# A change to a kernel

A Trainium2 kernel in Tile for eight cores. Each change is traced through the code before it is run; then its result is given, and at the end why.

## The inputs

From the reference program:

~~~python
kernel_name = 'mk_perceiver_d1_seqx_r2_476550'
~~~

The reference program's inputs, by name, type and shape, before any split over the cores:

~~~text
x: bfloat16 [1, 512, 512]
ctx_1024: bfloat16 [1, 8192, 512]
L0_xattn_in_proj_weight: bfloat16 [1536, 512]
L0_xattn_in_proj_bias: bfloat16 [1536]
L0_xattn_out_proj_weight: bfloat16 [512, 512]
L0_xattn_out_proj_bias: bfloat16 [512]
L0_attn_in_proj_weight: bfloat16 [1536, 512]
L0_attn_in_proj_bias: bfloat16 [1536]
L0_attn_out_proj_weight: bfloat16 [512, 512]
L0_attn_out_proj_bias: bfloat16 [512]
L0_ffn_W_gate: bfloat16 [512, 8]
L0_ffn_W_in: bfloat16 [8, 512, 2048]
L0_ffn_b_in: bfloat16 [8, 2048]
L0_ffn_W_out: bfloat16 [8, 2048, 512]
L0_ffn_b_out: bfloat16 [8, 512]
~~~

## The kernel

This version passes the check below.

~~~python
from concourse import mybir
import concourse.bass as bass
F32 = mybir.dt.float32
BF = mybir.dt.bfloat16
I32 = mybir.dt.int32
U32 = mybir.dt.uint32
AF = mybir.ActivationFunctionType
OP = mybir.AluOpType
AX = mybir.AxisListType
PSUM = bass.MemoryType.PSUM
GROUPS = [list(range(8))]
SCALE = 1.0 / float(32.0 ** 0.5)
EPS = 1e-5
BIG = 4096.0
def input_shard_spec():
    return {}
def kernel(tc, ins, outs):
    nc = tc.nc
    V, A, G, T, S = nc.vector, nc.scalar, nc.gpsimd, nc.tensor, nc.sync
    xw = ins["L0_xattn_in_proj_weight"]
    xb = ins["L0_xattn_in_proj_bias"]
    ctx = ins["ctx_1024"][0]
    x_in = ins["x"][0]
    with (
        tc.tile_pool(name="cst", bufs=1) as cst,
        tc.tile_pool(name="wk", bufs=2) as wk,
        tc.tile_pool(name="ps", bufs=1, space=PSUM) as ps,
    ):
        def psS():
            return ps.tile([128, 3, 512], F32, tag="S", name="S", bufs=2)
        def psM():
            return ps.tile([128, 512], F32, tag="M", name="M", bufs=1)
        def psMb():
            return ps.tile([128, 8, 128], BF, tag="M", name="Mb", bufs=1)
        iotaJ = cst.tile([128, 128], F32, name="iotaJ")
        G.iota(iotaJ[:], [[1, 128]], base=0, channel_multiplier=0, allow_small_or_imprecise_dtypes=True)
        iotaP = cst.tile([128, 1], F32, name="iotaP")
        G.iota(iotaP[:], [[0, 1]], base=0, channel_multiplier=1, allow_small_or_imprecise_dtypes=True)
        mhalf = cst.tile([128, 1], F32, name="mhalf")
        G.memset(mhalf[:], -0.5)
        onesb = cst.tile([128, 128], BF, name="onesb")
        V.memset(onesb[:], 1.0)
        Vaug = cst.tile([128, 8, 16, 33], BF, name="Vaug")
        G.memset(Vaug[:, :, :, 32:33], 1.0)
        pay = [cst.tile([128, 532], BF, name=f"pay{q}") for q in range(4)]
        for q in range(4):
            G.memset(pay[q][:, 528:532], 0.0)
        xs = cst.tile([128, 4, 512], BF, name="xs")
        A.dma_start(out=xs[:, 0], in_=x_in[0:128, :])
        A.dma_start(out=xs[:, 1], in_=x_in[128:256, :])
        bqk = cst.tile([128, 2, 4], BF, name="bqk")
        A.dma_start(out=bqk[:], in_=xb[0:1024].rearrange("(s c p) -> p s c", p=128, s=2), allow_slow_non_contiguous=True)
        WkT = cst.tile([128, 4, 512], BF, name="WkT")
        WqT = cst.tile([128, 4, 512], BF, name="WqT")
        WvT = cst.tile([128, 4, 512], BF, name="WvT")
        cT = cst.tile([128, 4, 1024], BF, name="cT")
        S.dma_start_transpose(WkT[:, :, 0:128], xw[512:640, :])
        pid_s = S.partition_id()
        pid_v = V.partition_id()
        S.dma_start_transpose(cT[:, :, 0:512], ctx[bass.ds(pid_s * 1024, 512), :])
        S.dma_start_transpose(WqT[:, :, 0:128], xw[0:128, :])
        S.dma_start_transpose(cT[:, :, 512:1024], ctx[bass.ds(pid_s * 1024 + 512, 512), :])
        S.dma_start_transpose(WvT[:], xw[1024:1536, :])
        S.dma_start_transpose(WkT[:, :, 128:512], xw[640:1024, :])
        S.dma_start_transpose(WqT[:, :, 128:512], xw[128:512, :])
        bv_bc = cst.tile([128, 512], BF, name="bv_bc")
        A.dma_start(out=bv_bc[:], in_=xb[1024:1536].unsqueeze(0).to_broadcast([128, 512]))
        A.dma_start(out=xs[:, 2:4], in_=x_in[256:512, :].rearrange("(t p) e -> p t e", p=128))
        WoT = cst.tile([128, 4, 512], BF, name="WoT")
        S.dma_start_transpose(WoT[:], ins["L0_xattn_out_proj_weight"][:, :])
        Wo2T = cst.tile([128, 4, 512], BF, name="Wo2T")
        S.dma_start_transpose(Wo2T[:], ins["L0_attn_out_proj_weight"][:, :])
        Wv2 = cst.tile([128, 4, 512], BF, name="Wv2")
        aw = ins["L0_attn_in_proj_weight"].rearrange("(c j t d) e -> t j d c e", t=3, d=32, j=4)[2]
        ab = ins["L0_attn_in_proj_bias"].rearrange("(c j t d) -> t j d c", t=3, d=32, j=4)[2]
        bv2 = cst.tile([128, 4], BF, name="bv2")
        for j in range(4):
            A.dma_start(out=Wv2[32 * j:32 * j + 32, :], in_=aw[j])
            A.dma_start(out=bv2[32 * j:32 * j + 32, :], in_=ab[j], allow_slow_non_contiguous=True)
        rows = cst.tile([1, 3, 512], BF, name="rows")
        A.dma_start(out=rows[:, 0], in_=ins["L0_xattn_out_proj_bias"][:].unsqueeze(0))
        A.dma_start(out=rows[:, 1], in_=ins["L0_attn_out_proj_bias"][:].unsqueeze(0))
        Wg = cst.tile([128, 4, 8], BF, name="Wg")
        A.dma_start(out=Wg[:], in_=ins["L0_ffn_W_gate"].rearrange("(c p) e -> p c e", p=128))
        S.dma_start(out=rows[:, 2], in_=ins["L0_ffn_b_out"][bass.ds(pid_s, 1), :])
        b_in = cst.tile([128, 16], BF, name="b_in")
        S.dma_start(out=b_in[:], in_=ins["L0_ffn_b_in"][bass.ds(pid_s, 1), :].rearrange("o (m p) -> p (o m)", p=128), allow_slow_non_contiguous=True)
        Win = cst.tile([128, 4, 2048], BF, name="Win")
        S.dma_start(out=Win[:], in_=ins["L0_ffn_W_in"][bass.ds(pid_s, 1)].rearrange("o (c p) m -> p (o c) m", p=128))
        Wout = cst.tile([128, 16, 512], BF, name="Wout")
        S.dma_start(out=Wout[:], in_=ins["L0_ffn_W_out"][bass.ds(pid_s, 1)].rearrange("o (m p) d -> p (o m) d", p=128))
        ident = cst.tile([128, 128], BF, name="ident")
        V.tensor_scalar(ident[:], iotaJ[:], iotaP[:], None, OP.is_equal)
        tri = cst.tile([128, 128], BF, name="tri")
        V.tensor_scalar(tri[:], iotaJ[:], iotaP[:], None, OP.is_gt)
        def rsqrt(var, n):
            v = wk.tile([128, n], F32, name="rs_v", tag=f"rs_v{n}")
            V.tensor_scalar(v[:], var, EPS, None, OP.add)
            yi = wk.tile([128, n], I32, name="rs_i", tag=f"rs_i{n}")
            V.tensor_scalar(yi[:], v[:].bitcast(I32), -0.5, float(0x5F3759DF), OP.mult, OP.add)
            y = yi[:].bitcast(F32)
            for _ in range(2):
                t = wk.tile([128, n], F32, name="rs_t", tag=f"rs_t{n}")
                if n == 1:
                    V.scalar_tensor_tensor(t[:], y, v[:], y, OP.mult, OP.mult)
                else:
                    V.tensor_tensor(t[:], y, y, OP.mult)
                    V.tensor_tensor(t[:], t[:], v[:], OP.mult)
                V.tensor_scalar(t[:], t[:], -0.5, 1.5, OP.mult, OP.add)
                y2 = wk.tile([128, n], F32, name="rs_y", tag=f"rs_y{n}", bufs=3)
                V.tensor_tensor(y2[:], y, t[:], OP.mult)
                y = y2[:]
            return y
        def layernorm(dst, src, pool=False):
            st = wk.tile([128, 6], F32, name="bn_s", bufs=4)
            V.bn_stats(st[:], src)
            mv = wk.tile([128, 2], F32, name="bn_m", bufs=4)
            V.bn_aggr(mv[:], st[:])
            if pool:
                ve = wk.tile([128, 1], F32, name="bn_e", bufs=4)
                V.tensor_scalar(ve[:], mv[:, 1:2], EPS, None, OP.add)
                rt = wk.tile([128, 1], F32, name="bn_r", bufs=4)
                G.tensor_tensor(rt[:], ve[:], mhalf[:], OP.pow)
                r = rt[:]
            else:
                r = rsqrt(mv[:, 1:2], 1)
            V.tensor_scalar(dst, src, mv[:, 0:1], r, OP.subtract, OP.mult)
        def transpose4(src, name, eng=None):
            pt = psMb()
            for c in range(4):
                T.transpose(pt[:, c], src[:, c * 128:(c + 1) * 128], ident[:])
            dst = wk.tile([128, 4, 128], BF, name=name)
            V.tensor_copy(dst[:], pt[:, 0:4])
            return dst
        xnT = cst.tile([128, 4, 512], BF, name="xnT")
        KT = cst.tile([128, 4, 1024], BF, name="KT")
        QT = cst.tile([128, 4, 512], BF, name="QT")
        xn = {}
        def ln_x(t):
            xn[t] = wk.tile([128, 512], BF, name="xn", bufs=4)
            layernorm(xn[t][:], xs[:, t], pool=True)
        def tr_x(t):
            pt = psMb()
            for c in range(4):
                T.transpose(pt[:, c], xn[t][:, c * 128:(c + 1) * 128], ident[:])
            V.tensor_copy(xnT[:, :, t * 128:(t + 1) * 128], pt[:, 0:4])
        def k_proj(g, n):
            m = psM()
            for c in range(4):
                T.matmul(m[:], lhsT=WkT[:, c, g * 128:(g + 1) * 128], rhs=cT[:, c, n * 512:(n + 1) * 512], start=(c == 0), stop=(c == 3))
            V.tensor_scalar(KT[:, g, n * 512:(n + 1) * 512], m[:], bqk[:, 1, g:g + 1], None, OP.add)
        def q_proj(g, p):
            m = psM()
            for c in range(4):
                T.matmul(m[:, 0:256], lhsT=WqT[:, c, g * 128:(g + 1) * 128], rhs=xnT[:, c, p * 256:(p + 1) * 256], start=(c == 0), stop=(c == 3))
            V.tensor_scalar(QT[:, g, p * 256:(p + 1) * 256], m[:, 0:256], bqk[:, 0, g:g + 1], None, OP.add)
        def v_proj(g, n):
            m = psM()
            for k in range(4):
                kt = n * 4 + k
                for c in range(4):
                    T.matmul(m[:, k * 128:(k + 1) * 128], lhsT=cT[:, c, kt * 128:(kt + 1) * 128], rhs=WvT[:, c, g * 128:(g + 1) * 128], start=(c == 0), stop=(c == 3))
            V.tensor_tensor(Vaug[:, n * 4:n * 4 + 4, 4 * g:4 * g + 4, 0:32], m[:].rearrange("p (k h d) -> p k h d", d=32, h=4),
                            bv_bc[:, g * 128:(g + 1) * 128].rearrange("p (h d) -> p h d", d=32).unsqueeze(1).to_broadcast([128, 4, 4, 32]), OP.add)
        banks = [(qb, g, hf, j) for g in range(4) for qb in (0, 1) for hf in range(2) for j in range(4)]
        banks += [(qb, g, hf, j) for qb in (2, 3) for g in range(4) for hf in range(2) for j in range(4)]
        units = [banks[i:i + 3] for i in range(0, 128, 3)]
        accs = {}
        last_exp = [None]
        def emit_qk(u):
            s = psS()
            n = len(units[u])
            for kt in range(4):
                for b, (qb, g, hf, j) in enumerate(units[u]):
                    k0 = (hf * 4 + kt) * 128
                    T.matmul(s[:, b, kt * 128:(kt + 1) * 128], lhsT=KT[32 * j:32 * j + 32, g, k0:k0 + 128],
                             rhs=QT[32 * j:32 * j + 32, g, qb * 128:(qb + 1) * 128], start=True, stop=True)
            p = wk.tile([128, 3, 512], BF, name="P", bufs=4)
            last_exp[0] = A.activation(p[:, 0:n], s[:, 0:n], AF.Exp, scale=SCALE)
            return p
        def emit_av(p, b, bank):
            qb, g, hf, j = bank
            if hf == 0 and j == 0:
                accs[qb, g] = ps.tile([128, 132], F32, tag="acc", name="acc", bufs=1)
            ac = accs[qb, g]
            for kt in range(4):
                T.matmul(ac[:, j * 33:(j + 1) * 33], lhsT=p[:, b, kt * 128:(kt + 1) * 128], rhs=Vaug[:, hf * 4 + kt, 4 * g + j, :],
                         start=(hf == 0 and kt == 0), stop=(hf == 1 and kt == 3), skip_group_check=True)
            if hf == 1 and j == 3:
                V.tensor_copy(pay[qb][:, g * 132:(g + 1) * 132], ac[:])
                if g == 3:
                    gather_partials(qb)
                return True
            return False
        parts = {}
        def gather_partials(qb):
            every = wk.tile([128, 8, 532], BF, name="parts", tag="parts", bufs=3)
            with tc.collective(replica_groups=GROUPS, shared_outs=[every[:]], sems=1) as cc:
                (r,) = cc.sems
                n = cc.remote_dma_broadcast_einops(every[:], pay[qb][:], remote_sem=r, repeat="R p f -> S p R f")
                cc.wait_inc(r, n, acquire=[every[:]])
            parts[qb] = every
        WcT = cst.tile([128, 4, 512], BF, name="WcT")
        bc = cst.tile([1, 512], BF, name="bc")
        def w_comb(ec):
            m = psM()
            for c in range(4):
                T.matmul(m[:], lhsT=Wv2[:, c, ec * 128:(ec + 1) * 128], rhs=Wo2T[:, c, :], start=(c == 0), stop=(c == 3))
            V.tensor_copy(WcT[:, ec, :], m[:])
        def b_comb():
            m = psM()
            for c in range(4):
                T.matmul(m[0:1, :], lhsT=bv2[:, c:c + 1], rhs=Wo2T[:, c, :], start=(c == 0), stop=(c == 3))
            V.tensor_tensor(bc[:], m[0:1, :], rows[:, 1], OP.add)
        x2 = cst.tile([128, 4, 512], F32, name="x2")
        x2n = cst.tile([128, 4, 512], BF, name="x2n")
        posm = cst.tile([128, 4, 8], F32, name="posm")
        comb = cst.tile([128, 4, 8], F32, name="comb")
        mask = cst.tile([128, 4, 8], BF, name="mask")
        sel = cst.tile([128, 4, 128], BF, name="sel")
        def proj512(dst_m, lT, W, brow):
            for c in range(4):
                T.matmul(dst_m[:], lhsT=lT[:, c, :], rhs=W[:, c, :], start=(c == 0), stop=False)
            T.matmul(dst_m[:], lhsT=onesb[0:1, :], rhs=brow, start=False, stop=True)
        def chain(qb):
            pt = parts[qb]
            t1 = wk.tile([128, 4, 532], BF, name="t1", bufs=1)
            V.tensor_tensor(t1[:], pt[:, 0:4], pt[:, 4:8], OP.add)
            t2 = wk.tile([128, 2, 532], BF, name="t2", bufs=1)
            V.tensor_tensor(t2[:], t1[:, 0:2], t1[:, 2:4], OP.add)
            t3 = wk.tile([128, 532], F32, name="t3", bufs=1)
            V.tensor_tensor(t3[:], t2[:, 0], t2[:, 1], OP.add)
            hv = t3[:, 0:528].rearrange("p (h d) -> p h d", d=33)
            rl = wk.tile([128, 16, 1], F32, name="rl")
            V.reciprocal(rl[:], hv[:, :, 32:33])
            on = wk.tile([128, 512], BF, name="on")
            V.tensor_tensor(on[:].rearrange("p (h d) -> p h d", d=32), hv[:, :, 0:32], rl[:].to_broadcast([128, 16, 32]), OP.mult)
            oT = transpose4(on, "oT")
            yield 1
            m = psM()
            proj512(m, oT, WoT, rows[:, 0])
            x1 = wk.tile([128, 512], F32, name="x1")
            V.tensor_tensor(x1[:], m[:], xs[:, qb], OP.add)
            x1n = wk.tile([128, 512], BF, name="x1n")
            layernorm(x1n[:], x1[:], pool=(qb == 3))
            yield 4
            x1T = transpose4(x1n, "x1T")
            yield 1
            m = psM()
            proj512(m, x1T, WcT, bc[:])
            V.tensor_tensor(x2[:, qb], m[:], x1[:], OP.add)
            layernorm(x2n[:, qb], x2[:, qb], pool=(qb == 3))
            yield 4
            x2T = transpose4(x2n[:, qb], "x2T")
            yield 1
            m = psM()
            for c in range(4):
                T.matmul(m[:, 0:8], lhsT=x2T[:, c, :], rhs=Wg[:, c, :], start=(c == 0), stop=(c == 3))
            lg = wk.tile([128, 8], F32, name="lg")
            V.tensor_copy(lg[:], m[:, 0:8])
            mx = wk.tile([128, 8], F32, name="mx")
            V.max(mx[:], lg[:])
            mi = wk.tile([128, 8], U32, name="mi")
            V.max_index(mi[:], mx[:], lg[:])
            mf = wk.tile([128, 2], F32, name="mf")
            V.tensor_copy(mf[:], mi[:, 0:2])
            d = wk.tile([128, 1], F32, name="d")
            V.tensor_tensor(d[:], mx[:, 0:1], mx[:, 1:2], OP.subtract)
            th = wk.tile([128, 1], F32, name="th")
            A.activation(th[:], d[:], AF.Tanh, scale=0.5)
            w = wk.tile([128, 2], F32, name="w")
            V.tensor_scalar(w[:, 0:1], th[:], 0.5, 0.5, OP.mult, OP.add)
            V.tensor_scalar(w[:, 1:2], th[:], -0.5, 0.5, OP.mult, OP.add)
            oh0 = wk.tile([128, 8], F32, name="oh0")
            oh1 = wk.tile([128, 8], F32, name="oh1")
            V.tensor_scalar(oh0[:], iotaJ[:, 0:8], mf[:, 0:1], None, OP.is_equal)
            V.tensor_scalar(oh1[:], iotaJ[:, 0:8], mf[:, 1:2], None, OP.is_equal)
            V.tensor_tensor(mask[:, qb], oh0[:], oh1[:], OP.add)
            V.tensor_scalar(oh0[:], oh0[:], w[:, 0:1], None, OP.mult)
            V.scalar_tensor_tensor(comb[:, qb], oh1[:], w[:, 1:2], oh0[:], OP.mult, OP.add)
            yield 3
            second = qb % 2 == 1
            m = psM()
            T.matmul(m[:, 0:8], lhsT=tri[:], rhs=mask[:, qb], start=True, stop=not second)
            if second:
                T.matmul(m[:, 0:8], lhsT=onesb[:], rhs=mask[:, qb - 1], start=False, stop=True)
            off = wk.tile([128, 8], F32, name="off")
            V.tensor_scalar(off[:], mask[:, qb], -BIG, BIG, OP.mult, OP.add)
            V.tensor_tensor(posm[:, qb], m[:, 0:8], off[:], OP.add)
            V.tensor_scalar(sel[:, qb], iotaJ[:], posm[:, qb, bass.ds(pid_v, 1)], None, OP.is_equal)
        yall = {}
        def moe(sb):
            qa = 2 * sb
            m = psM()
            for c in range(4):
                for t in range(2):
                    T.matmul(m[:, c * 128:(c + 1) * 128], lhsT=x2n[:, qa + t, c * 128:(c + 1) * 128], rhs=sel[:, qa + t], start=(t == 0), stop=(t == 1))
            xg = wk.tile([128, 4, 128], BF, name="xg")
            V.tensor_copy(xg[:], m[:].rearrange("p (c j) -> p c j", c=4))
            hp = wk.tile([128, 16, 128], BF, name="hp", bufs=1)
            h = wk.tile([128, 16, 128], BF, name="h", bufs=1)
            for half in range(2):
                s = psS()
                for i in range(8):
                    mt = half * 8 + i
                    for c in range(4):
                        T.matmul(s[:, i // 4, (i % 4) * 128:(i % 4 + 1) * 128], lhsT=Win[:, c, mt * 128:(mt + 1) * 128], rhs=xg[:, c, :], start=(c == 0), stop=(c == 3))
                V.tensor_tensor(hp[:, half * 8:half * 8 + 8], s[:, 0:2].rearrange("p a (b j) -> p (a b) j", j=128),
                                b_in[:, half * 8:half * 8 + 8].unsqueeze(2).to_broadcast([128, 8, 128]), OP.add)
                gi = A.activation(h[:, half * 8:half * 8 + 8], hp[:, half * 8:half * 8 + 8], AF.Gelu)
                tc.add_manual_dep(gi.ins, last_exp[0].ins.name, mybir.DependencyInfo(mybir.DependencyClass.NoSync, mybir.DependencyReason.DATA), reason="act table")
            m = psM()
            for mt in range(16):
                T.matmul(m[:], lhsT=h[:, mt, :], rhs=Wout[:, mt, :], start=(mt == 0), stop=False)
            T.matmul(m[:], lhsT=onesb[0:1, :], rhs=rows[:, 2], start=False, stop=True)
            yp = wk.tile([128, 512], BF, name="yp")
            V.tensor_copy(yp[:], m[:])
            every = wk.tile([128, 8, 512], BF, name="yall", tag="parts", bufs=3)
            with tc.collective(replica_groups=GROUPS, shared_outs=[every[:]], sems=1) as cc:
                (r,) = cc.sems
                n = cc.remote_dma_broadcast_einops(every[:], yp[:], remote_sem=r, repeat="R p f -> S p R f")
                cc.wait_inc(r, n, acquire=[every[:]])
            yall[sb] = every
        selT = {}
        def sel_T(qb):
            sw = wk.tile([128, 8, 128], BF, name="sw", bufs=1)
            for e in range(8):
                V.tensor_scalar(sw[:, e], iotaJ[:], posm[:, qb, e:e + 1], comb[:, qb, e:e + 1], OP.is_equal, OP.mult)
            pt = psMb()
            for e in range(8):
                T.transpose(pt[:, e], sw[:, e], ident[:])
            st = wk.tile([128, 8, 128], BF, name="st")
            V.tensor_copy(st[:], pt[:])
            selT[qb] = st
        def final(qb):
            m = psM()
            for e in range(8):
                T.matmul(m[:], lhsT=selT[qb][:, e, :], rhs=yall[qb // 2][:, e, :], start=(e == 0), stop=(e == 7))
            r = wk.tile([128, 512], BF, name="res")
            V.tensor_tensor(r[:], m[:], x2[:, qb], OP.add)
            S.dma_start(out=outs[0][0][qb * 128:(qb + 1) * 128, :], in_=r[:])
        nu = len(units)
        fill = {}
        def at(step, fn, *args):
            while step in fill and len(fill[step]) >= 1:
                step += 1
            fill.setdefault(step, []).append((fn, args))
        at(0, v_proj, 0, 0)
        at(1, v_proj, 0, 1)
        for g in (1, 2, 3):
            b0 = {1: 2, 2: 6, 3: 11}[g]
            at(b0, k_proj, g, 0)
            at(b0, q_proj, g, 0)
            at(b0, k_proj, g, 1)
            at(b0 + 2, v_proj, g, 0)
            at(b0 + 2, v_proj, g, 1)
        for t in (2, 3):
            at(17, tr_x, t)
        for g in range(4):
            at(17, q_proj, g, 1)
        for ec in range(4):
            at(20, w_comb, ec)
        at(20, b_comb)
        chains = []
        for q, st in ((0, 25), (1, 27), (2, 37)):
            chains.append([st, q, chain(q)])
        with tc.manual_schedule(engines={mybir.EngineType.PE}):
            for t in range(2):
                ln_x(t)
            k_proj(0, 0)
            tr_x(0)
            tr_x(1)
            q_proj(0, 0)
            k_proj(0, 1)
            for t in range(2, 4):
                ln_x(t)
            ptile = {}
            for u in range(nu + 2):
                if u < nu:
                    ptile[u] = emit_qk(u)
                rest = []
                if u >= 2:
                    todo = list(enumerate(units[u - 2]))
                    while todo:
                        b, bank = todo.pop(0)
                        if emit_av(ptile[u - 2], b, bank):
                            break
                    rest = todo
                for fn, args in fill.get(u, []):
                    fn(*args)
                for c in chains:
                    if u >= c[0] and c[2] is not None:
                        try:
                            c[0] = u + next(c[2])
                        except StopIteration:
                            c[2] = None
                for b, bank in rest:
                    emit_av(ptile[u - 2], b, bank)
        for c in chains:
            if c[2] is not None:
                for _ in c[2]:
                    pass
        moe(0)
        sel_T(0)
        for _ in chain(3):
            pass
        sel_T(1)
        moe(1)
        final(0)
        final(1)
        sel_T(2)
        sel_T(3)
        final(2)
        final(3)
~~~

## The check

Each version is built for the chip and then run in the instruction-level simulator with its race detector on. The run must end, and the outputs must be finite and agree with the reference within bounds. A version can fail by a data race, a semaphore race, a deadlock, NaN or inf, wrong values, a read of memory that it has not written, or a refusal by the build. The simulator fills memory that was never written with NaN and refuses most reads of bytes that still belong to an earlier tile. Tile gives a tile its slot at its first write; tiles of one tag take their slots in the order in which the code first writes them, while other ready work may be reordered; a deadlock over slots is found when the kernel is built.

## Change 1, to the kernel above

~~~diff
--- before.py
+++ after.py
@@ -7,6 +7,7 @@
 AF = mybir.ActivationFunctionType
 OP = mybir.AluOpType
 AX = mybir.AxisListType
+ET = mybir.EngineType
 PSUM = bass.MemoryType.PSUM
 GROUPS = [list(range(8))]
 SCALE = 1.0 / float(32.0 ** 0.5)
@@ -18,7 +19,7 @@
     nc = tc.nc
     V, A, G, T, S = nc.vector, nc.scalar, nc.gpsimd, nc.tensor, nc.sync
     xw = ins["L0_xattn_in_proj_weight"]
-    xb = ins["L0_xattn_in_proj_bias"]
+    xbias = ins["L0_xattn_in_proj_bias"]
     ctx = ins["ctx_1024"][0]
     x_in = ins["x"][0]
     with (
@@ -32,6 +33,8 @@
             return ps.tile([128, 512], F32, tag="M", name="M", bufs=1)
         def psMb():
             return ps.tile([128, 8, 128], BF, tag="M", name="Mb", bufs=1)
+        def psA():
+            return ps.tile([128, 512], F32, tag="acc", name="acc", bufs=1)
         iotaJ = cst.tile([128, 128], F32, name="iotaJ")
         G.iota(iotaJ[:], [[1, 128]], base=0, channel_multiplier=0, allow_small_or_imprecise_dtypes=True)
         iotaP = cst.tile([128, 1], F32, name="iotaP")
@@ -46,53 +49,61 @@
         for q in range(4):
             G.memset(pay[q][:, 528:532], 0.0)
         xs = cst.tile([128, 4, 512], BF, name="xs")
-        A.dma_start(out=xs[:, 0], in_=x_in[0:128, :])
-        A.dma_start(out=xs[:, 1], in_=x_in[128:256, :])
-        bqk = cst.tile([128, 2, 4], BF, name="bqk")
-        A.dma_start(out=bqk[:], in_=xb[0:1024].rearrange("(s c p) -> p s c", p=128, s=2), allow_slow_non_contiguous=True)
         WkT = cst.tile([128, 4, 512], BF, name="WkT")
         WqT = cst.tile([128, 4, 512], BF, name="WqT")
         WvT = cst.tile([128, 4, 512], BF, name="WvT")
         cT = cst.tile([128, 4, 1024], BF, name="cT")
-        S.dma_start_transpose(WkT[:, :, 0:128], xw[512:640, :])
-        pid_s = S.partition_id()
+        bqk = cst.tile([128, 2, 4], BF, name="bqk")
+        bv_bc = cst.tile([128, 512], BF, name="bv_bc")
+        with tc.manual_schedule(engines={ET.SP, ET.Activation}):
+            S.dma_start_transpose(WkT[:, :, 0:128], xw[512:640, :])
+            A.dma_start(out=xs[:, 0], in_=x_in[0:128, :])
+            S.dma_start_transpose(WqT[:, :, 0:128], xw[0:128, :])
+            A.dma_start(out=xs[:, 1], in_=x_in[128:256, :])
+            pid_s = S.partition_id()
+            S.dma_start_transpose(cT[:, :, 0:512], ctx[bass.ds(pid_s * 1024, 512), :])
+            A.dma_start(out=bqk[:], in_=xbias[0:1024].rearrange("(s c p) -> p s c", p=128, s=2), allow_slow_non_contiguous=True)
+            S.dma_start_transpose(cT[:, :, 512:1024], ctx[bass.ds(pid_s * 1024 + 512, 512), :])
+            A.dma_start(out=xs[:, 2:4], in_=x_in[256:512, :].rearrange("(t p) e -> p t e", p=128))
+            A.dma_start(out=bv_bc[:], in_=xbias[1024:1536].unsqueeze(0).to_broadcast([128, 512]))
+            dmy = cst.tile([1, 1], F32, name="dmy")
+            A.activation(dmy[:], onesb[0:1, 0:1], AF.Exp)
+            S.dma_start_transpose(WvT[:], xw[1024:1536, :])
+            S.dma_start_transpose(WkT[:, :, 128:512], xw[640:1024, :])
+            S.dma_start_transpose(WqT[:, :, 128:512], xw[128:512, :])
+            Wo2Tr = cst.tile([128, 4, 64], BF, name="Wo2Tr")
+            S.dma_start_transpose(Wo2Tr[:], ins["L0_attn_out_proj_weight"][bass.ds(pid_s * 64, 64), :])
+            xT = wk.tile([128, 4, 512], BF, name="xT", tag="bigB", bufs=1)
+            S.dma_start_transpose(xT[:], x_in[:, :])
+            WoT = cst.tile([128, 4, 512], BF, name="WoT")
+            S.dma_start_transpose(WoT[:], ins["L0_xattn_out_proj_weight"][:, :])
+            Wv2 = cst.tile([128, 4, 512], BF, name="Wv2")
+            aw = ins["L0_attn_in_proj_weight"].rearrange("(c j t d) e -> t j d c e", t=3, d=32, j=4)[2]
+            ab = ins["L0_attn_in_proj_bias"].rearrange("(c j t d) -> t j d c", t=3, d=32, j=4)[2]
+            bv2 = cst.tile([128, 4], BF, name="bv2")
+            for j in range(4):
+                S.dma_start(out=Wv2[32 * j:32 * j + 32, :], in_=aw[j])
+            bo_col = cst.tile([128, 4], BF, name="bo_col")
+            S.dma_start(out=bo_col[:], in_=ins["L0_xattn_out_proj_bias"].rearrange("(c p) -> p c", p=128), allow_slow_non_contiguous=True)
+            Won = wk.tile([128, 4, 512], BF, name="Won", tag="bigA", bufs=1)
+            S.dma_start(out=Won[:], in_=ins["L0_xattn_out_proj_weight"].rearrange("(c p) h -> p c h", p=128))
+            for j in range(4):
+                S.dma_start(out=bv2[32 * j:32 * j + 32, :], in_=ab[j], allow_slow_non_contiguous=True)
+            bo2r = cst.tile([1, 64], BF, name="bo2r")
+            S.dma_start(out=bo2r[:], in_=ins["L0_attn_out_proj_bias"][bass.ds(pid_s * 64, 64)].unsqueeze(0))
+            bo_row = cst.tile([1, 512], BF, name="bo_row")
+            S.dma_start(out=bo_row[:], in_=ins["L0_xattn_out_proj_bias"][:].unsqueeze(0))
+            Wg = cst.tile([128, 4, 8], BF, name="Wg")
+            S.dma_start(out=Wg[:], in_=ins["L0_ffn_W_gate"].rearrange("(c p) e -> p c e", p=128))
+            rowb = cst.tile([1, 512], BF, name="rowb")
+            S.dma_start(out=rowb[:], in_=ins["L0_ffn_b_out"][bass.ds(pid_s, 1), :])
+            b_in = cst.tile([128, 16], BF, name="b_in")
+            S.dma_start(out=b_in[:], in_=ins["L0_ffn_b_in"][bass.ds(pid_s, 1), :].rearrange("o (m p) -> p (o m)", p=128), allow_slow_non_contiguous=True)
+            Win = cst.tile([128, 4, 2048], BF, name="Win")
+            S.dma_start(out=Win[:], in_=ins["L0_ffn_W_in"][bass.ds(pid_s, 1)].rearrange("o (c p) m -> p (o c) m", p=128))
+            Wout = cst.tile([128, 16, 512], BF, name="Wout")
+            S.dma_start(out=Wout[:], in_=ins["L0_ffn_W_out"][bass.ds(pid_s, 1)].rearrange("o (m p) d -> p (o m) d", p=128))
         pid_v = V.partition_id()
-        S.dma_start_transpose(cT[:, :, 0:512], ctx[bass.ds(pid_s * 1024, 512), :])
-        S.dma_start_transpose(WqT[:, :, 0:128], xw[0:128, :])
-        S.dma_start_transpose(cT[:, :, 512:1024], ctx[bass.ds(pid_s * 1024 + 512, 512), :])
-        S.dma_start_transpose(WvT[:], xw[1024:1536, :])
-        S.dma_start_transpose(WkT[:, :, 128:512], xw[640:1024, :])
-        S.dma_start_transpose(WqT[:, :, 128:512], xw[128:512, :])
-        bv_bc = cst.tile([128, 512], BF, name="bv_bc")
-        A.dma_start(out=bv_bc[:], in_=xb[1024:1536].unsqueeze(0).to_broadcast([128, 512]))
-        A.dma_start(out=xs[:, 2:4], in_=x_in[256:512, :].rearrange("(t p) e -> p t e", p=128))
-        WoT = cst.tile([128, 4, 512], BF, name="WoT")
-        S.dma_start_transpose(WoT[:], ins["L0_xattn_out_proj_weight"][:, :])
-        Wo2T = cst.tile([128, 4, 512], BF, name="Wo2T")
-        S.dma_start_transpose(Wo2T[:], ins["L0_attn_out_proj_weight"][:, :])
-        Wv2 = cst.tile([128, 4, 512], BF, name="Wv2")
-        aw = ins["L0_attn_in_proj_weight"].rearrange("(c j t d) e -> t j d c e", t=3, d=32, j=4)[2]
-        ab = ins["L0_attn_in_proj_bias"].rearrange("(c j t d) -> t j d c", t=3, d=32, j=4)[2]
-        bv2 = cst.tile([128, 4], BF, name="bv2")
-        for j in range(4):
-            A.dma_start(out=Wv2[32 * j:32 * j + 32, :], in_=aw[j])
-            A.dma_start(out=bv2[32 * j:32 * j + 32, :], in_=ab[j], allow_slow_non_contiguous=True)
-        rows = cst.tile([1, 3, 512], BF, name="rows")
-        A.dma_start(out=rows[:, 0], in_=ins["L0_xattn_out_proj_bias"][:].unsqueeze(0))
-        A.dma_start(out=rows[:, 1], in_=ins["L0_attn_out_proj_bias"][:].unsqueeze(0))
-        Wg = cst.tile([128, 4, 8], BF, name="Wg")
-        A.dma_start(out=Wg[:], in_=ins["L0_ffn_W_gate"].rearrange("(c p) e -> p c e", p=128))
-        S.dma_start(out=rows[:, 2], in_=ins["L0_ffn_b_out"][bass.ds(pid_s, 1), :])
-        b_in = cst.tile([128, 16], BF, name="b_in")
-        S.dma_start(out=b_in[:], in_=ins["L0_ffn_b_in"][bass.ds(pid_s, 1), :].rearrange("o (m p) -> p (o m)", p=128), allow_slow_non_contiguous=True)
-        Win = cst.tile([128, 4, 2048], BF, name="Win")
-        S.dma_start(out=Win[:], in_=ins["L0_ffn_W_in"][bass.ds(pid_s, 1)].rearrange("o (c p) m -> p (o c) m", p=128))
-        Wout = cst.tile([128, 16, 512], BF, name="Wout")
-        S.dma_start(out=Wout[:], in_=ins["L0_ffn_W_out"][bass.ds(pid_s, 1)].rearrange("o (m p) d -> p (o m) d", p=128))
-        ident = cst.tile([128, 128], BF, name="ident")
-        V.tensor_scalar(ident[:], iotaJ[:], iotaP[:], None, OP.is_equal)
-        tri = cst.tile([128, 128], BF, name="tri")
-        V.tensor_scalar(tri[:], iotaJ[:], iotaP[:], None, OP.is_gt)
         def rsqrt(var, n):
             v = wk.tile([128, n], F32, name="rs_v", tag=f"rs_v{n}")
             V.tensor_scalar(v[:], var, EPS, None, OP.add)
@@ -181,13 +192,15 @@
         def emit_av(p, b, bank):
             qb, g, hf, j = bank
             if hf == 0 and j == 0:
-                accs[qb, g] = ps.tile([128, 132], F32, tag="acc", name="acc", bufs=1)
+                accs[qb, g] = psA()
             ac = accs[qb, g]
             for kt in range(4):
                 T.matmul(ac[:, j * 33:(j + 1) * 33], lhsT=p[:, b, kt * 128:(kt + 1) * 128], rhs=Vaug[:, hf * 4 + kt, 4 * g + j, :],
                          start=(hf == 0 and kt == 0), stop=(hf == 1 and kt == 3), skip_group_check=True)
             if hf == 1 and j == 3:
-                V.tensor_copy(pay[qb][:, g * 132:(g + 1) * 132], ac[:])
+                av = ac[:, 0:132].rearrange("p (h d) -> p h d", d=33)
+                V.tensor_copy(pay[qb][:, g * 128:(g + 1) * 128].rearrange("p (h d) -> p h d", d=32), av[:, :, 0:32])
+                V.tensor_copy(pay[qb][:, 512 + 4 * g:516 + 4 * g], av[:, :, 32])
                 if g == 3:
                     gather_partials(qb)
                 return True
@@ -200,56 +213,102 @@
                 n = cc.remote_dma_broadcast_einops(every[:], pay[qb][:], remote_sem=r, repeat="R p f -> S p R f")
                 cc.wait_inc(r, n, acquire=[every[:]])
             parts[qb] = every
-        WcT = cst.tile([128, 4, 512], BF, name="WcT")
-        bc = cst.tile([1, 512], BF, name="bc")
-        def w_comb(ec):
-            m = psM()
-            for c in range(4):
-                T.matmul(m[:], lhsT=Wv2[:, c, ec * 128:(ec + 1) * 128], rhs=Wo2T[:, c, :], start=(c == 0), stop=(c == 3))
-            V.tensor_copy(WcT[:, ec, :], m[:])
-        def b_comb():
-            m = psM()
-            for c in range(4):
-                T.matmul(m[0:1, :], lhsT=bv2[:, c:c + 1], rhs=Wo2T[:, c, :], start=(c == 0), stop=(c == 3))
-            V.tensor_tensor(bc[:], m[0:1, :], rows[:, 1], OP.add)
+        payW = cst.tile([128, 9, 64], BF, name="payW")
+        WcTr = cst.tile([128, 4, 64], BF, name="WcTr")
+        allW = cst.tile([128, 8, 9, 64], BF, name="allW")
+        def center_v():
+            for c in range(4):
+                st = wk.tile([128, 6], F32, name="bn_s", bufs=4)
+                V.bn_stats(st[:], Wv2[:, c])
+                mv = wk.tile([128, 2], F32, name="bn_m", bufs=4)
+                V.bn_aggr(mv[:], st[:])
+                V.tensor_scalar(Wv2[:, c], Wv2[:, c], mv[:, 0:1], None, OP.subtract)
+                G.tensor_scalar(xT[:, c], xT[:, c], bo_f[:, c:c + 1], None, OP.add)
+        def w_comb():
+            m = psM()
+            for ec in range(4):
+                for c in range(4):
+                    T.matmul(m[:, ec * 64:(ec + 1) * 64], lhsT=Wv2[:, c, ec * 128:(ec + 1) * 128], rhs=Wo2Tr[:, c, :], start=(c == 0), stop=(c == 3))
+            for c in range(4):
+                T.matmul(m[:, 256:320], lhsT=bv2[:, c:c + 1].to_broadcast([128, 128]), rhs=Wo2Tr[:, c, :], start=(c == 0), stop=False)
+            T.matmul(m[:, 256:320], lhsT=onesb[0:1, :], rhs=bo2r[:], start=False, stop=True)
+            V.tensor_copy(WcTr[:], m[:, 0:256].rearrange("p (c f) -> p c f", f=64))
+            V.tensor_copy(payW[:, 8], m[:, 256:320])
+        def g_comb():
+            m = psM()
+            for hc in range(4):
+                for c in range(4):
+                    T.matmul(m[:, hc * 64:(hc + 1) * 64], lhsT=Won[:, c, hc * 128:(hc + 1) * 128], rhs=WcTr[:, c, :], start=(c == 0), stop=(c == 3))
+            for t in range(4):
+                for c in range(4):
+                    T.matmul(m[:, 256 + t * 64:256 + (t + 1) * 64], lhsT=xT[:, c, t * 128:(t + 1) * 128], rhs=WcTr[:, c, :], start=(c == 0), stop=(c == 3))
+            V.tensor_copy(payW[:, 0:8], m[:].rearrange("p (c f) -> p c f", f=64))
+            with tc.collective(replica_groups=GROUPS, shared_outs=[allW[:]], sems=1) as cc:
+                (r,) = cc.sems
+                n = cc.remote_dma_broadcast_einops(allW[:], payW[:], remote_sem=r, repeat="R p a f -> S p R a f")
+                cc.wait_inc(r, n, acquire=[allW[:]])
         x2 = cst.tile([128, 4, 512], F32, name="x2")
         x2n = cst.tile([128, 4, 512], BF, name="x2n")
         posm = cst.tile([128, 4, 8], F32, name="posm")
         comb = cst.tile([128, 4, 8], F32, name="comb")
         mask = cst.tile([128, 4, 8], BF, name="mask")
         sel = cst.tile([128, 4, 128], BF, name="sel")
-        def proj512(dst_m, lT, W, brow):
-            for c in range(4):
-                T.matmul(dst_m[:], lhsT=lT[:, c, :], rhs=W[:, c, :], start=(c == 0), stop=False)
-            T.matmul(dst_m[:], lhsT=onesb[0:1, :], rhs=brow, start=False, stop=True)
         def chain(qb):
+            pool = qb == 3
             pt = parts[qb]
-            t1 = wk.tile([128, 4, 532], BF, name="t1", bufs=1)
-            V.tensor_tensor(t1[:], pt[:, 0:4], pt[:, 4:8], OP.add)
-            t2 = wk.tile([128, 2, 532], BF, name="t2", bufs=1)
-            V.tensor_tensor(t2[:], t1[:, 0:2], t1[:, 2:4], OP.add)
-            t3 = wk.tile([128, 532], F32, name="t3", bufs=1)
-            V.tensor_tensor(t3[:], t2[:, 0], t2[:, 1], OP.add)
-            hv = t3[:, 0:528].rearrange("p (h d) -> p h d", d=33)
-            rl = wk.tile([128, 16, 1], F32, name="rl")
-            V.reciprocal(rl[:], hv[:, :, 32:33])
-            on = wk.tile([128, 512], BF, name="on")
-            V.tensor_tensor(on[:].rearrange("p (h d) -> p h d", d=32), hv[:, :, 0:32], rl[:].to_broadcast([128, 16, 32]), OP.mult)
-            oT = transpose4(on, "oT")
+            ls = wk.tile([128, 16], F32, name="ls")
+            V.tensor_reduce(ls[:], pt[:, :, 512:528].rearrange("p r h -> p h r"), AX.X, OP.add)
+            rl = wk.tile([128, 16], F32, name="rl")
+            V.reciprocal(rl[:], ls[:])
+            rh = wk.tile([128, 2, 512], BF, name="rh", bufs=1)
+            rv = [rh[:, i].rearrange("p (h d) -> p h d", d=32) for i in range(2)]
+            rlb = rl[:].unsqueeze(2).to_broadcast([128, 16, 32])
+            V.tensor_copy(rv[0], rlb)
+            V.tensor_tensor(rv[1], rlb, rv[0], OP.subtract)
+            m = psM()
+            for c in range(4):
+                for i in range(2):
+                    T.matmul(m[:, c * 128:(c + 1) * 128], lhsT=rh[:, i, c * 128:(c + 1) * 128], rhs=ident[:], start=(i == 0), stop=(i == 1))
+            lb = wk.tile([128, 512], F32, name="lb", bufs=1)
+            V.tensor_copy(lb[:], m[:])
             yield 1
             m = psM()
-            proj512(m, oT, WoT, rows[:, 0])
-            x1 = wk.tile([128, 512], F32, name="x1")
+            for c in range(4):
+                for r in range(8):
+                    T.matmul(m[:, c * 128:(c + 1) * 128], lhsT=pt[:, r, c * 128:(c + 1) * 128], rhs=ident[:], start=(r == 0), stop=(r == 7))
+                if c == 1:
+                    yield "hold"
+            oT = wk.tile([128, 4, 128], BF, name="oT")
+            V.tensor_tensor(oT[:].rearrange("p c q -> p (c q)"), m[:], lb[:], OP.mult)
+            yield 1
+            m = psM()
+            for c in range(4):
+                T.matmul(m[:], lhsT=oT[:, c, :], rhs=WoT[:, c, :], start=(c == 0), stop=False)
+            T.matmul(m[:], lhsT=onesb[0:1, :], rhs=bo_row[:], start=False, stop=True)
+            x1 = wk.tile([128, 512], F32, name="x1", bufs=1)
             V.tensor_tensor(x1[:], m[:], xs[:, qb], OP.add)
-            x1n = wk.tile([128, 512], BF, name="x1n")
-            layernorm(x1n[:], x1[:], pool=(qb == 3))
-            yield 4
-            x1T = transpose4(x1n, "x1T")
+            st = wk.tile([128, 6], F32, name="bn_s", bufs=4)
+            V.bn_stats(st[:], x1[:])
+            mv = wk.tile([128, 2], F32, name="bn_m", bufs=4)
+            V.bn_aggr(mv[:], st[:])
+            x1b = wk.tile([128, 512], F32, name="x1b", bufs=1)
+            G.tensor_tensor(x1b[:].rearrange("p (r f) -> p r f", f=64), x1[:].rearrange("p (r f) -> p r f", f=64), allW[:, :, 8, :], OP.add)
+            if pool:
+                ve = wk.tile([128, 1], F32, name="bn_e", bufs=4)
+                V.tensor_scalar(ve[:], mv[:, 1:2], EPS, None, OP.add)
+                rt = wk.tile([128, 1], F32, name="bn_r", bufs=4)
+                G.tensor_tensor(rt[:], ve[:], mhalf[:], OP.pow)
+                r1 = rt[:]
+            else:
+                r1 = rsqrt(mv[:, 1:2], 1)
             yield 1
             m = psM()
-            proj512(m, x1T, WcT, bc[:])
-            V.tensor_tensor(x2[:, qb], m[:], x1[:], OP.add)
-            layernorm(x2n[:, qb], x2[:, qb], pool=(qb == 3))
+            for c in range(4):
+                T.matmul(m[:], lhsT=oT[:, c, :], rhs=allW[:, :, c, :], start=(c == 0), stop=(c == 3))
+            u = wk.tile([128, 512], F32, name="u", bufs=1)
+            V.tensor_tensor(u[:].rearrange("p (r f) -> p r f", f=64), m[:].rearrange("p (r f) -> p r f", f=64), allW[:, :, 4 + qb, :], OP.add)
+            V.scalar_tensor_tensor(x2[:, qb], u[:], r1, x1b[:], OP.mult, OP.add)
+            layernorm(x2n[:, qb], x2[:, qb], pool=pool)
             yield 4
             x2T = transpose4(x2n[:, qb], "x2T")
             yield 1
@@ -297,8 +356,8 @@
                     T.matmul(m[:, c * 128:(c + 1) * 128], lhsT=x2n[:, qa + t, c * 128:(c + 1) * 128], rhs=sel[:, qa + t], start=(t == 0), stop=(t == 1))
             xg = wk.tile([128, 4, 128], BF, name="xg")
             V.tensor_copy(xg[:], m[:].rearrange("p (c j) -> p c j", c=4))
-            hp = wk.tile([128, 16, 128], BF, name="hp", bufs=1)
-            h = wk.tile([128, 16, 128], BF, name="h", bufs=1)
+            hp = wk.tile([128, 16, 128], BF, name="hp", tag="bigA", bufs=1)
+            h = wk.tile([128, 16, 128], BF, name="h", tag="bigB", bufs=1)
             for half in range(2):
                 s = psS()
                 for i in range(8):
@@ -312,7 +371,7 @@
             m = psM()
             for mt in range(16):
                 T.matmul(m[:], lhsT=h[:, mt, :], rhs=Wout[:, mt, :], start=(mt == 0), stop=False)
-            T.matmul(m[:], lhsT=onesb[0:1, :], rhs=rows[:, 2], start=False, stop=True)
+            T.matmul(m[:], lhsT=onesb[0:1, :], rhs=rowb[:], start=False, stop=True)
             yp = wk.tile([128, 512], BF, name="yp")
             V.tensor_copy(yp[:], m[:])
             every = wk.tile([128, 8, 512], BF, name="yall", tag="parts", bufs=3)
@@ -358,25 +417,77 @@
             at(17, tr_x, t)
         for g in range(4):
             at(17, q_proj, g, 1)
-        for ec in range(4):
-            at(20, w_comb, ec)
-        at(20, b_comb)
+        at(19, w_comb)
+        at(20, g_comb)
         chains = []
-        for q, st in ((0, 25), (1, 27), (2, 37)):
-            chains.append([st, q, chain(q)])
-        with tc.manual_schedule(engines={mybir.EngineType.PE}):
+        for q, st in ((0, 28), (1, 30), (2, 39)):
+            chains.append([st, q, chain(q), False])
+        def step_chain(c, u):
+            try:
+                r = next(c[2])
+                c[3] = r == "hold"
+                c[0] = u + (1 if c[3] else r)
+            except StopIteration:
+                c[2] = None
+        bqf = cst.tile([128, 2, 4], F32, name="bqf")
+        bo_f = cst.tile([128, 4], F32, name="bo_f")
+        ident = cst.tile([128, 128], BF, name="ident")
+        tri = cst.tile([128, 128], BF, name="tri")
+        with tc.manual_schedule(engines={ET.PE, ET.DVE, ET.Activation}):
+            V.tensor_scalar(ident[:], iotaJ[:], iotaP[:], None, OP.is_equal)
+            V.tensor_scalar(tri[:], iotaJ[:], iotaP[:], None, OP.is_gt)
+            wrm = psA()
+            for i in range(40):
+                T.matmul(wrm[:, 0:128], lhsT=onesb[:], rhs=onesb[:], start=True, stop=True)
+            rr = []
+            for t in range(4):
+                xn[t] = wk.tile([128, 512], BF, name="xn", bufs=4)
+            def ln_stats(t):
+                st = wk.tile([128, 6], F32, name="bn_s", bufs=4)
+                V.bn_stats(st[:], xs[:, t])
+                mv = wk.tile([128, 2], F32, name="bn_m", bufs=4)
+                V.bn_aggr(mv[:], st[:])
+                ve = wk.tile([128, 1], F32, name="bn_e", bufs=4)
+                V.tensor_scalar(ve[:], mv[:, 1:2], EPS, None, OP.add)
+                rt = wk.tile([128, 1], F32, name="bn_r", bufs=4)
+                G.tensor_tensor(rt[:], ve[:], mhalf[:], OP.pow)
+                rr.append((mv, rt))
+            def ln_app(t):
+                V.tensor_scalar(xn[t][:], xs[:, t], rr[t][0][:, 0:1], rr[t][1][:], OP.subtract, OP.mult)
+            ln_stats(0)
+            ln_stats(1)
+            V.tensor_copy(bqf[:], bqk[:])
+            ln_app(0)
+            ln_app(1)
             for t in range(2):
-                ln_x(t)
-            k_proj(0, 0)
-            tr_x(0)
-            tr_x(1)
-            q_proj(0, 0)
-            k_proj(0, 1)
-            for t in range(2, 4):
-                ln_x(t)
-            ptile = {}
+                pt = ps.tile([128, 8, 128], BF, tag="M" if t == 0 else "acc", name="Mb", bufs=1)
+                for c in range(4):
+                    T.transpose(pt[:, c], xn[t][:, c * 128:(c + 1) * 128], ident[:])
+                V.tensor_copy(xnT[:, :, t * 128:(t + 1) * 128], pt[:, 0:4])
+            s0 = psS()
+            for c in range(4):
+                T.matmul(s0[:, 0, 0:256], lhsT=WqT[:, c, 0:128], rhs=xnT[:, c, 0:256], start=(c == 0), stop=(c == 3))
+            V.tensor_scalar(QT[:, 0, 0:256], s0[:, 0, 0:256], bqf[:, 0, 0:1], None, OP.add)
+            for n in range(2):
+                for c in range(4):
+                    T.matmul(s0[:, 1 + n], lhsT=WkT[:, c, 0:128], rhs=cT[:, c, n * 512:(n + 1) * 512], start=(c == 0), stop=(c == 3))
+                if n == 0:
+                    A.activation(KT[:, 0, 0:256], s0[:, 1, 0:256], AF.Identity, bias=bqf[:, 1, 0:1])
+                    V.tensor_scalar(KT[:, 0, 256:512], s0[:, 1, 256:512], bqf[:, 1, 0:1], None, OP.add)
+                    ptile0 = emit_qk(0)
+                else:
+                    V.tensor_scalar(KT[:, 0, 512:1024], s0[:, 2], bqf[:, 1, 0:1], None, OP.add)
+            ln_stats(2)
+            ln_stats(3)
+            ln_app(2)
+            ln_app(3)
+        with tc.manual_schedule(engines={ET.PE}):
+            V.tensor_copy(bo_f[:], bo_col[:])
+            ptile = {0: ptile0}
             for u in range(nu + 2):
-                if u < nu:
+                if u == 10:
+                    center_v()
+                if 0 < u < nu:
                     ptile[u] = emit_qk(u)
                 rest = []
                 if u >= 2:
@@ -388,18 +499,16 @@
                     rest = todo
                 for fn, args in fill.get(u, []):
                     fn(*args)
-                for c in chains:
-                    if u >= c[0] and c[2] is not None:
-                        try:
-                            c[0] = u + next(c[2])
-                        except StopIteration:
-                            c[2] = None
+                due = [c for c in chains if c[2] is not None and u >= c[0]]
+                due = [c for c in due if c[3]] or due
+                if due and u not in fill:
+                    step_chain(due[0], u)
                 for b, bank in rest:
                     emit_av(ptile[u - 2], b, bank)
-        for c in chains:
-            if c[2] is not None:
-                for _ in c[2]:
-                    pass
+        while any(c[2] is not None for c in chains):
+            due = [c for c in chains if c[2] is not None]
+            due = [c for c in due if c[3]] or due
+            step_chain(due[0], 0)
         moe(0)
         sel_T(0)
         for _ in chain(3):
~~~

### Trace

1. Hunks in order.
- `ET` alias; `xb` becomes `xbias`; new `psA` gives a full-bank `[128, 512]` tile under tag `acc`, bufs 1.
- Loads move under a manual order for SP and Activation. `Wo2T`, `rows` go; `Wo2Tr`, `xT` (tag `bigB`), `Won` (tag `bigA`), `bo_col`, `bo2r`, `bo_row`, `rowb`, `dmy` come.
- `emit_av` writes `pay` as 512 values then 16 sums.
- `center_v`, `w_comb`, `g_comb`, a new collective into `allW`.
- `chain` rewritten with a `"hold"` yield in the middle of a PSUM tile.
- `hp`, `h` share tags `bigA`, `bigB`.
- A scheduler `step_chain`, one chain step per unit.
- A prologue under manual PE, DVE and Activation order.

2. Load block. Every crossbar transpose is on SP, so there is one transposing stream; the Trainium skill says two streams would corrupt each other, and the plain copies on Activation are not transposes. `Wo2Tr` takes 64 rows by 512 columns into `[128, 4, 64]`: 64 is a multiple of 16 and each block starts on a 128-byte step. `dmy` reads `onesb`, already written by `V.memset(onesb[:], 1.0)`. No load waits for a slot, since `bigA` and `bigB` are fresh. The manual SP order therefore cannot stall on later work.

3. Names. Is any used before it exists? `center_v` uses `bo_f`, made before the loop and written by `V.tensor_copy(bo_f[:], bo_col[:])` before u = 10. `ident` is filled at the head of the prologue, ahead of the first transpose. `rows` has no remaining use: `rowb[:]`, `bo2r[:]` and `bo_row[:]` replace it.

4. Payload. For g = 3 the copies write 384:512 and 524:528. With g = 0..3, bytes of 0:528 are all written, and 528:532 comes from `G.memset(pay[q][:, 528:532], 0.0)`. `av` covers columns 0:132 of `acc`, exactly j*33 for four j. The wider tile still occupies one bank.

5. PSUM space: S 2 x 3 banks, M 1, acc 1, total 8. In SBUF, the removed `Wo2T`, `WcT`, `t1`, `t2`, `t3` and others exceed the new `allW` (9216 bytes) and small tiles; no growth.

6. Prologue. `wrm` takes acc with 40 finished matmuls, then t = 0 takes M and t = 1 takes acc; each earlier use precedes on PE. `s0` uses one S slot, `emit_qk(0)` the other. Unit 0 holds g 0, hf 0, j 0..2, so it reads KT columns 0:512 and QT 0:128, both written by then. Could Activation and Vector collide on `s0[:, 1, 0:256]` and `s0[:, 1, 256:512]`, the same bank? Reads against reads do collide on the chip, but Tile serializes any same-bank pair of two engines inside a tensor, so the two are ordered. DVE order needs GpSimd's pow and PE's results only from earlier code; no cycle. The four `bn_m` and `bn_r` tiles fit bufs 4.

7. Fill steps. v 0, 1; g 1 takes 2..6; g 2 takes 7, 8, 9 after finding 6 busy, with v at 10, 11; g 3 takes 12, 13, 14 and 15, 16; `tr_x` 17, 18; `q_proj` 19..22; `w_comb` 23; `g_comb` 24. The g 1 names are ready for unit 5: bank 16 is the first with g = 1 (8 qb 0 plus 8 qb 1 per g), in unit 5; k and q land by 4. Bank 32 opens g 2, unit 10, k done by 9. Bank 48 opens g 3, unit 16, k done by 14. AV for bank 32 runs at u = 12 with its V at 10 and 11. AV for bank 48 runs at u = 18, V at 15 and 16. For qb 2, bank 64 is unit 21: it needs `q_proj(0, 1)` at 19.

8. The hold. M has one slot, kept across units. Does another M user get in? Fill ends at 24 and chains start at 28. A held chain has `c[0] = u + 1` and is preferred by `[c for c in due if c[3]]`; the drain loop repeats that preference. AV uses acc and QK uses S, so the slot has no rival.

9. Single-buffer tiles across interleaved chains: could chain 1 write `x1b` while chain 0 still needs it? By hand, with stages S1..S8: chain 0 S1..S5 at 28..32, sleeping to 36; chain 1 S1..S3 at 33..35; chain 0 S6, S7 at 36, 37; chain 1 S4, S5 at 38, 39; chain 0 S8 at 40; chain 2 S1, S2, S3 at 41, 42, 43 (held, so ahead of chain 1); chain 1 S6 at 44. The drain finishes chain 1, then chain 2 from S4. `x1b` lives S4 to S5 with no other S4 between; `lb` lives S1 to S3 likewise. `oT` has two slots and at most two live tiles. `r1` is read before `layernorm` turns `rs_y` again.

10. Tag `parts`, 3 slots. Gathers: qb 0 after bank 55 at u = 20, qb 1 after bank 63 at 23, qb 2 after bank 95 at 33, qb 3 after bank 127 at 44. The fourth needs slot 0, last read by chain 0 S3 at 30. `yall` 0 needs slot 1, read last at 35; `yall` 1 needs slot 2, read last at 43. All releases come from earlier code.

11. `bigA`, `bigB`: `Won` and `xT` are last read in `g_comb` at 24, long before `moe(0)`; all are 4096 bytes per partition.

12. Arithmetic. LN before a linear map equals r times the map with rows centered over the input: `center_v` subtracts the mean over e from each row of `Wv2`. `WcTr` is [e, f]; `g_comb` gives blocks 0..3 as Wo^T Wc^T by h and 4..7 as (x + bo) Wc^T by token, since `xT` gained `bo_f`. `allW[:, :, 4 + qb, :]` and index 8, the bias including `bo2r`, match those places. `u * r1 + x1b` is the former x2. The `rh` high and low parts times `ident` give the transposed reciprocals repeated over 32, and `pt` times `ident` sums and transposes eight partials. Rounding of `allW` to bf16 is new but small.

13. Groups inside each bank in `w_comb`, `g_comb` and `chain` close before the next `start`, so clearing written-bits loses nothing. `center_v` and `x1b` on GpSimd touch SBUF only. `u` and `oT` have one PSUM input each.

14. `remote_dma_broadcast_einops` with `"R p a f -> S p R a f"` has an extra axis, and `rhs=allW[:, :, c, :]` is 8 by 64 against a flat 512 output. Counts agree; the builder's code is not printed.

15. No fault follows from the printed lines. The riskiest new access is the M tile held across a yield, closed by `due = [c for c in due if c[3]] or due` and fill ending at 24. The remaining doubt is builder acceptance and rounding near a routing tie. The forecast is a pass.

Verdict before the run: it passes the check (chance of passing: 80 in 100).

### Result

The version passed the check.

## Why change 1 passed

A near version deadlocked:

~~~text
concourse.bass_interp.DeadlockException: Deadlock detected!
Tile M_1666 (needed by I-1667, InstMatmult from kernel.py::307) is waiting for a slot of tag 'M' (without tag= or offset=, a tile's tag is its name) of pool 'ps' (bufs=1); all of that tag's slots are held by M_1613.
If the tiles on a line above must be live at the same time, raise bufs= for their tag or give some of them another tag.
Core 0, ins I-1668, InstMatmult from kernel.py::307 deadlocked waiting for instruction I-1667, InstMatmult from kernel.py::307 to start in instruction I-1668
[cut]
~~~

From that version to this one:

~~~diff
--- before.py
+++ after.py
@@ -278,5 +278,5 @@
                     T.matmul(m[:, c * 128:(c + 1) * 128], lhsT=pt[:, r, c * 128:(c + 1) * 128], rhs=ident[:], start=(r == 0), stop=(r == 7))
                 if c == 1:
-                    yield 1
+                    yield "hold"
             oT = wk.tile([128, 4, 128], BF, name="oT")
             V.tensor_tensor(oT[:].rearrange("p c q -> p (c q)"), m[:], lb[:], OP.mult)
@@ -422,5 +422,12 @@
         chains = []
         for q, st in ((0, 28), (1, 30), (2, 39)):
-            chains.append([st, q, chain(q)])
+            chains.append([st, q, chain(q), False])
+        def step_chain(c, u):
+            try:
+                r = next(c[2])
+                c[3] = r == "hold"
+                c[0] = u + (1 if c[3] else r)
+            except StopIteration:
+                c[2] = None
         bqf = cst.tile([128, 2, 4], F32, name="bqf")
         bo_f = cst.tile([128, 4], F32, name="bo_f")
@@ -493,16 +500,14 @@
                 for fn, args in fill.get(u, []):
                     fn(*args)
-                for c in chains:
-                    if u >= c[0] and c[2] is not None:
-                        try:
-                            c[0] = u + next(c[2])
-                        except StopIteration:
-                            c[2] = None
+                due = [c for c in chains if c[2] is not None and u >= c[0]]
+                due = [c for c in due if c[3]] or due
+                if due and u not in fill:
+                    step_chain(due[0], u)
                 for b, bank in rest:
                     emit_av(ptile[u - 2], b, bank)
-        for c in chains:
-            if c[2] is not None:
-                for _ in c[2]:
-                    pass
+        while any(c[2] is not None for c in chains):
+            due = [c for c in chains if c[2] is not None]
+            due = [c for c in due if c[3]] or due
+            step_chain(due[0], 0)
         moe(0)
         sel_T(0)
~~~

The change could most easily have broken at the PSUM tile that `chain` keeps across a yield. Tag `M` has `bufs=1`. At `if c == 1:` half the matmuls into `m` are issued, and the rest come after the yield, while PE order is fixed by `tc.manual_schedule(engines={ET.PE})`. The deciding rule comes from the code and the message: in a fixed PE order, no other `M` tile may be first written between the two halves.

The near version yielded 1 there and stepped every due chain each unit. By hand, chain 1 reaches its half tile at u = 31. At u = 32 the loop steps chain 0 first, whose next `psM()` matmul then precedes chain 1's remaining matmuls. That matmul waits for the slot, and the release stands behind it. The message shows this shape: `M_1666` waits for tag 'M', held by `M_1613`, and I-1668 waits for I-1667. Counted from the hunk at line 278, `kernel.py::307` is the matmul with `rhs=allW[:, :, c, :]`, which is chain 0's step at u = 32. The message does not name the chain that holds `M_1613`; the count above makes it chain 1.

Now `yield "hold"` sets `c[3]`, and `due = [c for c in due if c[3]] or due` makes the holder next, both in the loop and in the drain. One step per unit keeps the other chains out of `M`; fill ends at 24, before the chains start at 28, and QK and AV use `S` and `acc`.

On a chip. No chip run of this version is shown, and a pass in the simulator leaves that open.

The trace in hindsight. The forecast was right. Step 8 decided it: it asked who else could take `M` during the hold and closed that with the preference for a held chain. Step 9's hand schedule recounts correctly (chain 0 at 28 to 32, chain 1 at 33 to 35, chain 2 held before u = 43), as do the fill steps of step 7 and the gathers of step 10. Step 14 rested on builder code not printed; the pass settles that the extra axis and the 8 by 64 operand are accepted. It also settles step 15's doubt about rounding, for the test's inputs.

To carry over. When a generator yields with a `bufs=1` PSUM tile half written under a manual PE order, list every other user of that tag and find the line that makes the holder resume before any of them, in the drain loop too.
